# A change to a kernel

A Trainium2 kernel in raw Bass. Each change is traced through the code before it is run; then its result is given, and at the end why.

## The inputs

From the reference program:

~~~python
kernel_name = 'mk_lm_tower_d2_tok_ids768_r4_847d4d'
~~~

The reference program's inputs, by name, type and shape:

~~~text
x: int32 [64, 128]
itok_BS_0_255: int32 [64, 128]
mask_BS_i1_0: int32 [64, 128]
itok_BS_0_511: int32 [64, 128]
L0_tok_word_table: float32 [7500, 192]
L0_tok_demo_table: float32 [64, 192]
L0_tok_posi_table: float32 [128, 192]
L0_tok_seg_table: float32 [2, 192]
L0_tok_ln_gamma: float32 [192]
L0_tok_ln_beta: float32 [192]
L0_attn_Wqkv_w: float32 [576, 192]
L0_attn_Wqkv_b: float32 [576]
L0_attn_Wproj_w: float32 [192, 192]
L0_attn_Wproj_b: float32 [192]
L0_ffn_gate_w: float32 [192, 4]
L0_ffn_gate_b: float32 [4]
L0_ffn_gate_center: float32 [4]
L0_ffn_w1: float32 [4, 192, 768]
L0_ffn_b1: float32 [4, 768]
L0_ffn_w2: float32 [4, 768, 192]
L0_ffn_b2: float32 [4, 192]
L1_attn_W_in: float32 [768, 192]
L1_attn_conv_w: float32 [384, 4]
L1_attn_conv_b: float32 [384]
L1_attn_W_xproj: float32 [44, 384]
L1_attn_W_dt: float32 [384, 12]
L1_attn_b_dt: float32 [384]
L1_attn_A_log: float32 [384, 16]
L1_attn_D_param: float32 [384]
L1_attn_W_out: float32 [192, 384]
L1_ffn_router_w: float32 [192, 8]
L1_ffn_router_b: float32 [8]
L1_ffn_w1: float32 [8, 192, 768]
L1_ffn_b1: float32 [8, 768]
L1_ffn_w2: float32 [8, 768, 192]
L1_ffn_b2: float32 [8, 192]
~~~

## The kernel

This version passes the check below. Parts that the changes do not touch are left out, as marked.

~~~python
from contextlib import ExitStack
import concourse.bass as bass
from concourse import mybir
ALU = mybir.AluOpType
ACT = mybir.ActivationFunctionType
AX = mybir.AxisListType.X
F32 = mybir.dt.float32
BF16 = mybir.dt.bfloat16
I32 = mybir.dt.int32
U32 = mybir.dt.uint32
P = 128
B = 64
C = 192
CR = C - P
G = 4
NG = B // G
TOK = G * P
TG = 2
TT = TG * P
HEADS, HD = 12, 16
RG = 4
HC = HEADS // RG
# ... lines 23 to 25 left out
BIG = 1.0e10
class Phase(ExitStack):
# ... lines 28 to 30 left out
    def sem(self, name):
        self.sems.append(self.enter_context(self.nc.semaphore(name)))
        return self.sems[-1]
    def software(self, K, n):
        return [K.software.pop() for _ in range(n)]
# ... lines 36 to 46 left out
def stand_alone(eng, go):
    eng.sem_inc(go, 1)
class LayerNorm:
    def __init__(self, nc, ctx, name, eps, K):
        self.nc, self.eps, self.const, self.go = nc, eps, K.mhalf, K.go
        sb = lambda n, s: ctx.enter_context(nc.sbuf_tensor(f"{name}_{n}", s, F32))
        sem = lambda n: ctx.sem(f"{name}_{n}")
# ... lines 54 to 59 left out
    def stats(self, dve, g, src):
        for j in range(G):
            dve.bn_stats(self.bn[:, j, :], src(j)).then_inc(self.bn_done, 1)
        for j in range(G):
            dve.wait_ge(self.bn_done, g * G + j + 1)
            stand_alone(dve, self.go)
            dve.bn_aggr(self.mv[:, j, :], self.bn[:, j, :]).then_inc(self.mv_done, 1)
    def rstd(self, pool, g):
        pool.wait_ge(self.mv_done, g * G + G)
        stand_alone(pool, self.go)
        pool.tensor_scalar(self.ve[:, :], self.mv[:, :, 1], self.eps, None, ALU.add).then_inc(self.eps_done, 1)
        pool.wait_ge(self.eps_done, g + 1)
        pool.tensor_tensor(self.rs[:, :], self.ve[:, :], self.const[:, 0:G], ALU.pow).then_inc(self.rs_done, 1)
    def normalise(self, dve, g, src, dst, done):
        dve.wait_ge(self.rs_done, g + 1)
        for j in range(G):
            dve.tensor_scalar(dst(j), src(j), self.mv[:, j, 0:1], self.rs[:, j:j + 1],
                              ALU.subtract, ALU.mult).then_inc(done, 1)
def constants(nc, ctx, A):
    sb = lambda n, s, dt=F32: ctx.enter_context(nc.sbuf_tensor(n, s, dt))
    sem = lambda n: ctx.sem(n)
    K = type("Constants", (), {})()
    K.ident = sb("ident", [P, P])
    K.identb = sb("identb", [P, P], BF16)
# ... lines 84 to 90 stand in the diff
        def _(pool):
            pool.memset(K.ident[:, :], 0.0).then_inc(zeroed, 1)
            pool.memset(K.identb[:, :], 0.0).then_inc(zeroed, 1)
            pool.memset(K.mhalf[:, :], -0.5)
            pool.memset(K.ones[:, :], 1.0)
            pool.wait_ge(zeroed, 2)
            for t in (K.ident, K.identb):
# ... lines 98 to 124 stand in the diff
        zTa, zTb = sb("zTa", [P, TOK]), sb("zTb", [CR + 1, TOK])
        V = [sb(f"V{i}", [P, G, HEADS, 32]) for i in range(2)]
        qT = [sb(f"qT{i}", [P, HC, TOK]) for i in range(2)]
        NE = 8
        mx = sb("mx", [P, NE, HC])
        S = sb("S", [P, NE, HC, P])
        ST = sb("ST", [P, NE, HC, P])
        OT = sb("OT", [P, 2, HC, P])
        ri = sb("ri", [P, 2, HEADS])
        at = sb("at", [P, 2, C])
# ... lines 135 to 144 stand in the diff
        s_sc, s_mx, s_sub, s_exp = sem("scores_ready"), sem("max_ready"), sem("sub_ready"), sem("exp_ready")
        s_pT, s_pTc, s_pv = sem("probsT_ready"), sem("probsT_copied"), sem("pv_ready")
        s_OT, s_O, s_V = sem("heads_copied"), sem("heads_back"), sem("V_cleared")
        s_ri, s_at, s_aT, s_aTc = sem("rowsum_inv"), sem("att_ready"), sem("attT_ready"), sem("attT_copied")
        s_pr, s_out = sem("proj_ready"), sem("res_ready")
        OB, TB, FB = (5, 6), 4, 7
# ... lines 151 to 158 stand in the diff
            (wqp_a[:, :].rearrange("p (h x) -> p h x", x=32)[:, :, 0:HD],
             A["WqkvT"][0:P, 0:C].rearrange("k (h d) -> k h d", d=HD)),
            (wqp_b[0:CR, :].rearrange("p (h x) -> p h x", x=32)[:, :, 0:HD],
             A["WqkvT"][P:C, 0:C].rearrange("k (h d) -> k h d", d=HD)),
            (wqp_b[CR:CR + 1, :].rearrange("p (h x) -> p h x", x=32)[:, :, 0:HD],
             A["bqkv"][0:1, 0:C].rearrange("k (h d) -> k h d", d=HD)),
            (wq_a[:, :], A["WqkvT"][0:P, 0:C]), (wq_b[0:CR, :], A["WqkvT"][P:C, 0:C]),
            (wq_b[CR:CR + 1, :], A["bqkv"][0:1, 0:C]),
# ... lines 167 to 208 stand in the diff
                    j = (u - lag) // RG
                    if j < G and (not isinstance(g, int) or g * G + j >= 0):
                        step(eng, g + j // G if j < 0 else g, j % G if j < 0 else j)
            def unit(step, eng, g, u, lag):
                v = u - lag
                if v < UN and (not isinstance(g, int) or g * UN + v >= 0):
                    step(eng, g - 1 if v < 0 else g, v % UN)
            def front_at(table, steps, eng, g, nxt, i, u):
                for name, at in table.items():
                    if at == u and nxt is not None:
                        steps[name](eng, nxt, 1 - i)
                    elif at == u + UN and not first(g):
                        steps[name](eng, g, i)
            def every_group(eng, body):
                body(eng, 0, 1, 0, range(UN))
                with eng.Fori(0, NG // 2 - 1) as i:
                    body(eng, i * 2 + 1, i * 2 + 2, 1, range(UN))
                    body(eng, i * 2 + 2, i * 2 + 3, 0, range(UN))
                body(eng, NG - 1, None, 1, range(UN + max(LH, LR, LB, LU) + 1))
# ... lines 228 to 246 stand in the diff
                    pool.wait_ge(loaded, 16 * len(WEIGHTS))
                pool.tensor_tensor(xn[:, :, :], xn[:, :, :], gam[:, :].unsqueeze(1).to_broadcast([P, G, C]),
                                   ALU.mult).then_inc(s_gam, 1)
                pool.wait_ge(s_gam, g + 1)
                if not isinstance(g, int) or g > 0:
                    pool.wait_ge(s_h1kept, g)
                pool.tensor_tensor(h1[:, :, :], xn[:, :, :], bet[:, :].unsqueeze(1).to_broadcast([P, G, C]),
                                   ALU.add).then_inc(s_h1, 1)
# ... lines 255 to 290 stand in the diff
                def norm2():
# ... lines 292 to 299 stand in the diff
                s_ps = bank[:, u % RG, 0:HC * P].rearrange("p (c k) -> p c k", c=HC)
                if u >= NE or not isinstance(g, int) or g > 0:
                    dve.wait_ge(s_pT, n - NE + 1)
                dve.reduce_max(mx[:, u % NE, :], s_ps, AX).then_inc(s_mx, 1)
                dve.wait_ge(s_mx, n + 1)
                dve.tensor_tensor(S[:, u % NE, :, :], s_ps,
                                  mx[:, u % NE, :].unsqueeze(2).to_broadcast([P, HC, P]),
                                  ALU.subtract).then_inc(s_sub, 1)
            def dve_norm_att(dve, g, j):
# ... lines 309 to 311 left out
                dve.reciprocal(ri[:, j % 2, :], O[:, :, HD]).then_inc(s_ri, 1)
                dve.wait_ge(s_ri, n + 1)
                if j >= 2 or not isinstance(g, int) or g > 0:
                    dve.wait_ge(s_aT, n - 1)
                dve.tensor_tensor(at[:, j % 2, :].rearrange("p (h d) -> p h d", h=HEADS), O[:, :, 0:HD],
                                  ri[:, j % 2, :].unsqueeze(2).to_broadcast([P, HEADS, HD]),
                                  ALU.mult).then_inc(s_at, 1)
            def dve_residual(dve, g, j):
# ... lines 320 to 323 left out
                hs = H[:, bass.ds(g * G + j, 1), :]
                dve.tensor_tensor(hs, hs, bank[:, OB[j % 2], 256:256 + C].unsqueeze(1), ALU.add).then_inc(s_out, 1)
            def dve_body(dve, g, nxt, i, units):
                front = dve_front(dve, nxt) if nxt is not None else {}
                for u in units:
                    if u < UN:
                        dve_unit(dve, g, u)
                    for step, lag in ((dve_residual, LH), (dve_norm_att, LN)):
                        tile(step, dve, g, u, lag)
                    for name, step in front.items():
                        if DVE_AT[name] == u:
# ... lines 335 to 340 stand in the diff
            def act_loads(act):
                for dst, src in WEIGHTS:
                    act.dma_start(dst, src).then_inc(loaded, 16)
            def act_keep(act, g):
                act.wait_ge(s_h1, g + 1)
                act.copy(H[:, bass.ds(g * G, G), :], h1[:, :, :]).then_inc(s_h1kept, 1)
            def act_zT(act, g, k):
                if k == 0 and (not isinstance(g, int) or g > 0):
                    act.wait_ge(s_qps, g * 5)
                act.wait_ge(s_zTps, g * 2 + k + 1)
                if k == 0:
                    act.copy(zTa[:, :], bank[:, front(g, "zT0"), :]).then_inc(s_zT, 1)
                else:
                    act.copy(zTb[0:CR, :], bank[0:CR, front(g, "zT1"), :]).then_inc(s_zT, 1)
            def act_q(act, g, i, k):
                act.wait_ge(s_qps, g * 5 + k + 1)
                if k < HC:
                    act.copy(qT[i][:, k, :], bank[:, front(g, f"q{k}"), :]).then_inc(s_q, 1)
                else:
                    b = k - HC
                    if isinstance(g, int) and g == 0:
                        act.wait_ge(s_V, 4)
                    act.copy(V[i][:, 2 * b:2 * b + 2, :, 0:HD],
                             bank[:, front(g, f"q{k}"), 0:2 * C].rearrange("p (j h d) -> p j h d", j=2, h=HEADS)).then_inc(s_q, 1)
            def act_exp(act, g, u):
                act.wait_ge(s_sub, g * UN + u + 1)
                act.activation(S[:, u % NE, :, :], S[:, u % NE, :, :], ACT.Exp, scale=HD ** -0.5).then_inc(s_exp, 1)
            def act_pT(act, g, u):
                n = g * UN + u
                act.wait_ge(s_pT, n + 1)
                act.copy(ST[:, u % NE, :, :], bank[:, TB, 0:HC * P].rearrange("p (c k) -> p c k", c=HC)).then_inc(s_pTc, 1)
            def act_OT(act, g, j):
# ... lines 373 to 376 left out
                act.copy(OT[:, j % 2, :, :], bank[:, OB[j % 2], 0:HC * P].rearrange("p (c q) -> p c q", c=HC)).then_inc(s_OT, 1)
# ... lines 378 to 390 left out
            ACT_STEPS = {"keep": lambda act, g, i: act_keep(act, g)}
            ACT_STEPS.update({f"zT{k}": lambda act, g, i, k=k: act_zT(act, g, k) for k in range(2)})
            ACT_STEPS.update({f"q{k}": lambda act, g, i, k=k: act_q(act, g, i, k) for k in range(HC + 2)})
            @block.scalar
            def _(act):
                act_loads(act)
# ... lines 397 to 421 stand in the diff
                for j in range(G):
                    f = front(g, f"zT{k}")
                    o, v = (bank[:, f, j * P:(j + 1) * P], z[:, j, 0:P]) if k == 0 else (bank[0:CR, f, j * P:(j + 1) * P], z[:, j, P:C])
                    mm = pe.transpose(o, v, K.ident[:, :])
                mm.then_inc(s_zTps, 1)
            def pe_q(pe, g, k):
                if k == 0:
                    pe.wait_ge(s_zT, g * 2 + 2)
                    if isinstance(g, int) and g == 0:
                        pe.wait_ge(loaded, 16 * len(WEIGHTS))
                elif not isinstance(g, int) or g > 0:
                    pe.wait_ge(s_q, g * 5 + k)
                if k < HC:
                    o = bank[:, front(g, f"q{k}"), :]
                    pe.matmul(o, wqp_a[:, k * P:(k + 1) * P], zTa[:, :], start=True, stop=False)
                    pe.matmul(o, wqp_b[:, k * P:(k + 1) * P], zTb[:, :], start=False, stop=True).then_inc(s_qps, 1)
                else:
                    for j in (2 * (k - HC), 2 * (k - HC) + 1):
                        o = bank[:, front(g, f"q{k}"), (j % 2) * C:(j % 2 + 1) * C]
                        sl = slice(j * P, (j + 1) * P)
                        pe.matmul(o, zTa[:, sl], wq_a[:, :], start=True, stop=False)
                        mm = pe.matmul(o, zTb[:, sl], wq_b[:, :], start=False, stop=True)
                    mm.then_inc(s_qps, 1)
            def pe_scores(pe, g, j, i):
                n = (g * G + j) * RG
                if j == 0 and isinstance(g, int) and g == 0:
                    pe.wait_ge(s_q, HC + 2)
                elif j == 0:
                    pe.wait_ge(s_q, g * 5 + HC)
# ... lines 451 to 454 left out
                for c in range(HC):
                    for r in range(RG):
                        q = qT[i][32 * r:32 * r + HD, c, j * P:(j + 1) * P]
                        mm = pe.matmul(bank[:, r, c * P:(c + 1) * P], q, q, start=False, stop=(c == HC - 1))
                        if c == HC - 1:
                            mm.then_inc(s_sc, 1)
            def pe_probsT(pe, g, u):
# ... lines 462 to 465 left out
                for c in range(HC):
                    mm = pe.transpose(bank[:, TB, c * P:(c + 1) * P], S[:, u % NE, c, :], K.ident[:, :])
                mm.then_inc(s_pT, 1)
            def pe_pv(pe, g, j, i):
                n = g * G + j
                pe.wait_ge(s_pTc, n * RG + RG)
                if j % 2 == 0:
                    pe.wait_ge(s_q, g * 5 + HC + j // 2 + 1)
                if j >= 2 or not isinstance(g, int) or g > 0:
                    pe.wait_ge(s_out, n - 1)
                for c in range(HC):
                    for r in range(RG):
                        mm = pe.matmul(bank[32 * r:32 * r + 32, OB[j % 2], c * P:(c + 1) * P], V[i][:, j, RG * c + r, :],
                                       ST[:, (j * RG + r) % NE, c, :], start=True, stop=True)
                mm.then_inc(s_pv, 1)
            def pe_O(pe, g, j):
                pe.wait_ge(s_OT, g * G + j + 1)
                for c in range(HC):
                    mm = pe.transpose(bank[:, OB[j % 2], c * P:(c + 1) * P], OT[:, j % 2, c, :], K.ident[:, :])
                mm.then_inc(s_O, 1)
# ... lines 486 to 488 left out
                pe.transpose(bank[0:CR, OB[j % 2], P:2 * P], at[:, j % 2, P:C], K.ident[:, :]).then_inc(s_aT, 1)
            def pe_proj(pe, g, j):
                n = g * G + j
                pe.wait_ge(s_aTc, 2 * n + 2)
                o = bank[:, OB[j % 2], 256:256 + C]
# ... lines 494 to 500 stand in the diff
                for u in units:
                    if u < UN and u % RG == 0:
                        pe_scores(pe, g, u // RG, i)
                    tile(lambda pe, g, j: pe_pv(pe, g, j, i if u >= LV else 1 - i), pe, g, u, LV)
                    tile(pe_O, pe, g, u, LO)
                    tile(pe_aT, pe, g, u, LA)
                    tile(pe_proj, pe, g, u, LR)
                    if u < UN:
                        front_at(PE_AT, PE_STEPS, pe, g, nxt, i, u)
                    unit(pe_probsT, pe, g, u, LT)
            @block.tensor
            def _(pe):
                for step in PE_STEPS.values():
                    step(pe, 0, 0)
                every_group(pe, pe_body)
def expert_tiles_of(E, top):
    rows = top * B * P
    NF = -(-(rows - E * (TOK - 1)) // TOK)
    NS = (rows - NF * TOK + E * (TT - 1)) // TT
    assert NF % 2 == 1 and (NF + NS) % 2 == 0
    return NF, NF + NS, NF * G + NS * TG
def expert_phase(nc, name, A, H, bank, K, E, top, center, Zd, Y, out=None):
# ... lines 523 to 525 left out
        sb = lambda n, s, dt=F32: ctx.enter_context(nc.sbuf_tensor(f"{name}_{n}", s, dt))
# ... lines 527 to 538 left out
def router_pass(nc, name, A, H, bank, K, E, Zd, L):
    with Phase(nc) as ctx:
        sb = lambda n, s, dt=F32: ctx.enter_context(nc.sbuf_tensor(f"{name}r_{n}", s, dt))
        sem = lambda n: ctx.sem(f"{name}r_{n}")
# ... lines 543 to 548 left out
        loaded, ones = sem("loaded"), sem("ones")
# ... lines 550 to 555 left out
        def pairs(eng, body):
# ... lines 557 to 560 left out
        with nc.Block() as block:
            @block.sync
            def _(sp):
                for dst, src in ((gw_a[:, :], A[name + "_gate"][0:P, :]), (gw_b[0:CR, :], A[name + "_gate"][P:C, :]),
                                 (gw_b[CR:CR + 1, :], A[name + "_gate_b"])):
                    sp.dma_start(dst, src).then_inc(loaded, 16)
                def body(i, first, last):
                    for b in two:
                        g = i * 2 + b
                        sp.wait_ge(s_z, g * G + G)
                        sp.dma_start(Zv[:, bass.ds(g * G, G), :], z[b][:, :, :]).then_inc(s_kept[b], 16)
# ... lines 572 to 601 left out
            def _(act):
# ... lines 603 to 613 left out
                def keep(i, b):
                    g = i * 2 + b
                    act.wait_ge(s_lg, g + 1)
                    act.copy(L[:, :, bass.ds(g * G, G)], bank[:, 3 * b + 2, 0:G * E].rearrange("p (j e) -> p e j", j=G)).then_inc(s_L, 1)
# ... lines 618 to 631 left out
            def _(pe):
                def transposes(i, b, first):
# ... lines 634 to 637 left out
                    for j in range(G):
                        mm = pe.transpose(bank[:, 3 * b, j * P:(j + 1) * P], z[b][:, j, 0:P], K.ident[:, :])
                    mm.then_inc(s_zTps, 1)
                    for j in range(G):
                        mm = pe.transpose(bank[0:CR, 3 * b + 1, j * P:(j + 1) * P], z[b][:, j, P:C], K.ident[:, :])
                    mm.then_inc(s_zTps, 1)
# ... lines 644 to 650 left out
                def back(i, b):
                    pe.wait_ge(s_lTc, i * 2 + b + 1)
                    stand_alone(pe, K.go)
                    for j in range(G):
                        mm = pe.transpose(bank[:, 3 * b + 2, j * E:(j + 1) * E], lgT[b][:, j * P:(j + 1) * P], K.ident[0:E, 0:E])
                    mm.then_inc(s_lg, 1)
# ... lines 657 to 665 left out
                pe.wait_ge(loaded, 48)
# ... lines 667 to 670 left out
def routing(nc, name, A, bank, K, E, top, center, NF, NT, NJ, L, posf, wgt, ex_i):
    with Phase(nc) as ctx:
        sb = lambda n, s, dt=F32: ctx.enter_context(nc.sbuf_tensor(f"{name}q_{n}", s, dt))
        sem = lambda n: ctx.sem(f"{name}q_{n}")
# ... lines 675 to 694 left out
        s_tri, s_row, s_cen = sem("tri_zeroed"), sem("rows_ready"), sem("center_in")
# ... lines 696 to 698 left out
        with nc.Block() as block:
            @block.gpsimd
            def _(pool):
                pool.memset(tri[:, :], 1.0).then_inc(s_tri, 1)
                pool.iota(irow[:, :], pattern=[[1, 64]], base=0, channel_multiplier=0).then_inc(s_tri, 1)
                pool.wait_ge(s_tri, 2)
                pool.affine_select(out=tri[:, :], in_=tri[:, :], compare_op=ALU.is_gt, fill=0.0, base=0,
                                   pattern=[[1, P]], channel_multiplier=-1).then_inc(s_row, 1)
                pool.tensor_copy(row[:, :], irow[:, :]).then_inc(s_row, 1)
            if center:
                @block.sync
                def _(sp):
                    sp.dma_start(cen[:, :], A[center].partition_broadcast(P)).then_inc(s_cen, 16)
# ... lines 712 to 717 left out
            def _(pe):
                pe.wait_ge(s_all, 1)
                pe.wait_ge(s_row, 2)
                a = Aall[:, :, :].rearrange("p e t -> p (e t)")
                pe.matmul(bank[:, 0, 0:E * B], tri[:, :], a, start=True, stop=True)
                pe.matmul(bank[:, 1, 0:E * B], K.ones[:, :], a, start=True, stop=True).then_inc(s_rank, 1)
            @block.vector
            def _(dve):
                done = [0]
                def step(ins):
                    done[0] += 1
                    ins.then_inc(s_step, 1)
                    dve.wait_ge(s_step, done[0])
                dve.wait_ge(s_row, 2)
# ... lines 732 to 800 left out
def slot_rows(nc, name, bank, K, top, NH, posf, row_i, home_i):
    with Phase(nc) as ctx:
        sb = lambda n, s, dt=F32: ctx.enter_context(nc.sbuf_tensor(f"{name}v_{n}", s, dt))
        sem = lambda n: ctx.sem(f"{name}v_{n}")
        NC, two = top * B, range(2)
        W, NB = 8, top * B // 8
# ... lines 807 to 819 left out
        with nc.Block() as block:
            @block.gpsimd
            def _(pool):
                pool.iota(line_i[:, :], pattern=[[1, max(P, NH)]], base=0, channel_multiplier=0).then_inc(s_lines, 1)
                pool.iota(val_i[:, :, :], pattern=[[1, top], [top * P, B]], base=1, channel_multiplier=top).then_inc(s_lines, 1)
                pool.iota(spare_i[:, :], pattern=[[P, NH]], base=top * B * P, channel_multiplier=1).then_inc(s_lines, 1)
# ... lines 826 to 830 left out
            def _(dve):
# ... lines 832 to 840 left out
                for i in range(NB):
# ... lines 842 to 844 left out
                    dve.tensor_tensor(at_hi[b][:, :, :], line[:, 0:NH].unsqueeze(1).to_broadcast([P, W, NH]),
                                      hi[:, part].unsqueeze(2).to_broadcast([P, W, NH]), ALU.is_equal).then_inc(s_hi, 1)
                    dve.tensor_tensor(at_lo[b][:, :, :], line[:, 0:P].unsqueeze(1).to_broadcast([P, W, P]),
                                      lo[:, part].unsqueeze(2).to_broadcast([P, W, P]), ALU.is_equal).then_inc(s_lo, 1)
                done = [0]
                def step(ins):
                    done[0] += 1
                    ins.then_inc(s_end, 1)
                    dve.wait_ge(s_end, done[0])
# ... lines 854 to 872 left out
            def _(pe):
                for i in range(NB):
                    b = i % 2
                    pe.wait_ge(s_lo, i + 1)
                    for w in range(W):
                        pe.wait_ge(s_mark, i * W + w + 1)
                        mm = pe.matmul(bank[:, 0, 0:NH], at_lo[b][:, w, :], marked[b][:, w, :], start=(i == 0 and w == 0), stop=(i == NB - 1 and w == W - 1))
                    mm.then_inc(s_sum, 1)
def expert_tiles(nc, name, A, bank, K, NF, NT, ex_i, row_i, home_i, Zd, Y):
    with Phase(nc) as ctx:
        sb = lambda n, s, dt=F32: ctx.enter_context(nc.sbuf_tensor(f"{name}t_{n}", s, dt))
        sem = lambda n: ctx.sem(f"{name}t_{n}")
# ... lines 885 to 900 left out
        s_row, s_home = sem("row_ready"), sem("home_ready")
# ... lines 902 to 909 left out
        YB = (5, 6)
# ... lines 911 to 922 left out
        with nc.Block() as block:
            @block.sync
            def _(sp):
                def load(i, b, w):
# ... lines 927 to 930 left out
                    sp.dma_start(w1a[b][:, :], W1[bass.ds(e, 1), 0:P, :].rearrange("a k n -> k (a n)")).then_inc(s_w[b], 16)
                    for f in two:
                        sp.dma_start(w1b[b][f * CR:(f + 1) * CR, :].rearrange("k (m n) -> k m n", n=P),
                                     W1[bass.ds(e, 1), P:C, :].rearrange("a k (m f n) -> k (a m) f n", f=2, n=P)[:, :, f, :]).then_inc(s_w[b], 16)
                    sp.dma_start(b1[b][:, :], B1[bass.ds(e, 1), :, :].rearrange("a p m -> p (a m)")).then_inc(s_w[b], 16)
# ... lines 936 to 1029 left out
            def _(pe):
                def transposes(i, b, w):
# ... lines 1032 to 1035 left out
                    for j in range(w):
                        mm = pe.transpose(bank[:, 0, j * P:(j + 1) * P], x[b][:, j, 0:P], K.ident[:, :])
                    mm.then_inc(s_xTps, 1)
                    for j in range(w):
                        mm = pe.transpose(bank[0:CR, 1, j * P:(j + 1) * P], x[b][:, j, P:C], K.ident[:, :])
# ... lines 1041 to 1054 left out
                def second(i, b, w):
                    s = i * 2 + b
                    pe.wait_ge(s_gelu, s * HK + HK)
                    for j in range(w):
                        if j >= 2 or not (isinstance(i, int) and i == 0 and b == 0):
                            pe.wait_ge(s_y, cols(s, w) + j - 1)
                        for m in range(HK):
                            mm = pe.matmul(bank[:, YB[j % 2], 0:C], h[b][:, m, j * P:(j + 1) * P], w2[b][:, m, :],
# ... lines 1063 to 1082 left out
def combine(nc, name, H, top, wgt, Y, out):
    NR = 4
    with Phase(nc) as ctx:
        sb = lambda n, s, dt=F32: ctx.enter_context(nc.sbuf_tensor(f"{name}c_{n}", s, dt))
        sem = lambda n: ctx.sem(f"{name}c_{n}")
# ... lines 1088 to 1093 left out
        with nc.Block() as block:
# ... lines 1095 to 1113 left out
            def _(dve):
                def add(i, b):
# ... lines 1116 to 1129 left out
DC, NS, TAPS, R = 3, 16, 4, 12
PB, PD, PJ = 64, 96, 44
def mamba_weights(nc, ctx, A):
    sb = lambda n, s, dt=F32: ctx.enter_context(nc.sbuf_tensor(f"m_{n}", s, dt))
    W = type("MambaWeights", (), {})()
# ... lines 1135 to 1140 left out
    W.loaded = ctx.sem("m_loaded")
# ... lines 1142 to 1157 left out
def mamba_phase(nc, A, H, bank, K, Y, BCd, W):
    with Phase(nc) as ctx:
        sb = lambda n, s, dt=F32: ctx.enter_context(nc.sbuf_tensor(f"m_{n}", s, dt))
        sem = lambda n: ctx.sem(f"m_{n}")
# ... lines 1162 to 1173 left out
        NB = 7
# ... lines 1175 to 1184 left out
        bdt, Ac, Dp, wo, loaded = W.bdt, W.Ac, W.Dp, W.wo, W.loaded
# ... lines 1186 to 1202 left out
        NX, AHEAD, LAG = 8, 2, 3
# ... lines 1204 to 1220 left out
        def later(g, d=0):
# ... lines 1222 to 1238 left out
        def chain(g, d, norm=True, first=False):
            s = g * 2 + d
            gl = g + d
            hh = lambda j: H[:, bass.ds(gl * G + j, 1), :].rearrange("p a c -> p (a c)")
            deep = not isinstance(g, int) or g > 0
            front = lambda c: (NB, 0, 1)[c] if first else NB
# ... lines 1245 to 1253 left out
            def dve_rows(dve, i):
                hs = H[:, bass.ds(gl * G + 2 * i, 2), :]
                dve.wait_ge(s_copied, gl * 2 + i + 1)
                dve.tensor_tensor(hs, bank[:, 6, 0:2 * C].rearrange("p (j c) -> p j c", j=2), hs, ALU.add).then_inc(s_added, 1)
# ... lines 1258 to 1261 left out
            def pool_rstd(pool):
# ... lines 1263 to 1265 left out
                pool.tensor_tensor(mrs[:, :], ln.mv[:, :, 0], ln.rs[:, :], ALU.mult).then_inc(s_mrs, 1)
                pool.wait_ge(s_mrs, gl * 2 + 1)
                stand_alone(pool, K.go)
                pool.tensor_scalar(mrs[:, :], mrs[:, :], -1.0, None, ALU.mult).then_inc(s_mrs, 1)
            def act_norm(act):
                act.wait_ge(s_mrs, gl * 2 + 2)
                for j in range(G):
                    act.activation(z[:, j, :], hh(j), ACT.Identity, bias=mrs[:, j:j + 1], scale=ln.rs[:, j:j + 1]).then_inc(s_z, 1)
            def pe_zT(pe, i):
# ... lines 1275 to 1281 left out
                for j in range(G):
                    o, v = (bank[:, front(i), j * P:(j + 1) * P], z[:, j, 0:P]) if i == 0 else (bank[0:CR, front(i), j * P:(j + 1) * P], z[:, j, P:C])
                    mm = pe.transpose(o, v, K.ident[:, :])
                mm.then_inc(s_zTps, 1)
            def act_zT(act, i):
# ... lines 1287 to 1289 left out
                if i == 0:
                    act.copy(zTa[:, :], bank[:, front(i), :]).then_inc(s_zT, 1)
                else:
                    act.copy(zTb, bank[0:CR, front(i), :]).then_inc(s_zT, 1)
            def pe_x(pe, c):
# ... lines 1295 to 1300 left out
                pe.matmul(bank[:, front(c), :], win_b[:, m], zTb, start=False, stop=True).then_inc(s_xps, 1)
            def act_x(act, c):
# ... lines 1303 to 1305 left out
                act.copy(xp[:, c, :, TAPS - 1:TAPS - 1 + P], seqs(bank[:, front(c), :])).then_inc(s_xp, 1)
            def pe_gate(pe, c):
# ... lines 1308 to 1313 left out
                pe.matmul(bank[:, front(c), :], win_b[:, m], zTb, start=False, stop=True).then_inc(s_zps, 1)
            def act_gate(act, c):
# ... lines 1316 to 1318 left out
                act.copy(gz[:, c, :], bank[:, front(c), :]).then_inc(s_zc, 1)
            def pe_conv(pe, c):
# ... lines 1321 to 1326 left out
                for k in range(TAPS):
                    o = k if d == 0 else 2 * (TAPS - 1) - k
                    mm = pe.matmul(bank[:, front(c), :], dg[:, c, k, :], xp[:, c, :, o:o + P], start=(k == 0), stop=(k == TAPS - 1))
                mm.then_inc(s_cvps, 1)
            def act_conv(act, c):
# ... lines 1332 to 1335 left out
                act.activation(xc[d][:, c, :], bank[:, front(c), :], ACT.Identity, bias=cb[:, c:c + 1]).then_inc(s_cv, 1)
# ... lines 1337 to 1343 left out
            def pe_proj(pe):
# ... lines 1345 to 1349 left out
                for c in range(DC):
                    mm = pe.matmul(bank[PB:PB + PJ, NB, :], wx[:, c, :], xc[d][:, c, :], start=(c == 0), stop=(c == DC - 1))
                mm.then_inc(s_pjps, 1)
# ... lines 1353 to 1358 left out
            def pe_dt(pe, c):
# ... lines 1360 to 1363 left out
                pe.matmul(bank[:, front(c), :], wdt[:, c * P:(c + 1) * P], low[PD:PD + R, :], start=True, stop=True).then_inc(s_dtps, 1)
            def act_abs(act, c):
# ... lines 1366 to 1372 left out
                act.activation(e[d][:, c, :], bank[:, front(c), :], ACT.Abs, bias=bdt[:, c:c + 1]).then_inc(s_abs, 1)
                act.activation(r[:, c, :], bank[:, front(c), :], ACT.Relu, bias=bdt[:, c:c + 1]).then_inc(s_abs, 1)
# ... lines 1375 to 1389 left out
            def pe_sp(pe, c):
# ... lines 1391 to 1394 left out
                for k, t in enumerate((r, e[d], w1[d], lw)):
                    mm = pe.matmul(bank[:, front(c), :], K.ident[:, :], t[:, c, :], start=(k == 0), stop=(k == 3))
                mm.then_inc(s_spps, 1)
            def act_sp(act, c):
                act.wait_ge(s_spps, s * DC + c + 1)
                act.copy(dt[d][:, c, :], bank[:, front(c), :]).then_inc(s_sp, 1)
            def dve_u(dve, c):
                dve.wait_ge(s_sp, s * DC + c + 1)
                dve.tensor_tensor(u[d][:, c, :], bank[:, front(c), :], xc[d][:, c, :], ALU.mult).then_inc(s_u, 1)
# ... lines 1404 to 1445 left out
        def pe_sum(pe, g, d, n, c):
# ... lines 1447 to 1450 left out
            mm = pe.matmul(bank[:, c, :], K.ident[:, :], xh[n % NX][:, c, :], start=False, stop=(d == 1 and n == NS - 1))
            mm.then_inc(s_red, 1)
        def pe_out(pe, g, i):
# ... lines 1454 to 1459 left out
            for j in (2 * i, 2 * i + 1):
                for c in range(DC):
                    mm = pe.matmul(bank[:, NB, (j % 2) * C:(j % 2 + 1) * C], ys[:, c, j * P:(j + 1) * P],
                                   wo[:, c, :], start=(c == 0), stop=(c == DC - 1))
            mm.then_inc(s_ops, 1)
# ... lines 1465 to 1476 left out
        def dve_scan(dve, g, d, p):
# ... lines 1478 to 1489 left out
            dve.tensor_tensor_scan(o, bank[:, 3 + p % 3, way], xh[n % NX][:, c, way], 0.0, ALU.mult, ALU.add).then_inc(s_h, 1)
        def dve_read(dve, g, d, p):
# ... lines 1492 to 1497 left out
            dve.tensor_tensor(xh[n % NX][:, c, :], bank[:, 6, :], Cb[q % RC][:, n % QN, :], ALU.mult).then_inc(s_prv, 1)
        def pool_read(pool, g, d, n):
# ... lines 1500 to 1505 left out
            pool.tensor_tensor(v, v, Cb[q % RC][:, n % QN, :].unsqueeze(1).to_broadcast([P, DC, TOK]), ALU.mult).then_inc(s_prp, 1)
        def pool_dBx(pool, g, d, n):
# ... lines 1508 to 1515 left out
            pool.tensor_tensor(xh[n % NX][:, :, :], u[d][:, :, :], Bb[q % RB][:, n % QN, :].unsqueeze(1).to_broadcast([P, DC, TOK]),
                               ALU.mult).then_inc(s_dBx, 1)
        def dve_y(dve, g, c):
# ... lines 1519 to 1521 left out
            dve.tensor_tensor(ys[:, c, :], bank[:, c, :], gz[:, c, :], ALU.mult).then_inc(s_gy, 1)
        def dve_out(dve, g, i):
            dve.wait_ge(s_ops, g * 2 + i + 1)
            hs = H[:, bass.ds(g * G + 2 * i, 2), :]
            dve.scalar_tensor_tensor(hs, bank[:, NB, 0:2 * C].rearrange("p (j c) -> p j c", j=2), 0.5, hs,
                                     ALU.mult, ALU.add).then_inc(s_out, 1)
        def sp_rows(sp, g):
# ... lines 1529 to 1531 left out
            sp.dma_start(z[:, :, :], rows[:, bass.ds(g * G, G), :]).then_inc(s_got, 16)
# ... lines 1533 to 1536 left out
        def sp_in(sp, t, done, lo, d, q):
            rows = BCd[d, lo + q * QN:lo + (q + 1) * QN, :].rearrange("n t -> (n t)")
            sp.dma_start(t[q % len(t)][:, :, :].rearrange("p n t -> p (n t)"), rows.partition_broadcast(P)).then_inc(done[q % len(t)], 16)
# ... lines 1540 to 1554 left out
        def sums_at(carry):
            plan, done = [], -LAG * DC
# ... lines 1557 to 1568 left out
        def slot(eng, name, g, d, steps, main, last):
# ... lines 1570 to 1591 left out
        with nc.Block() as block:
# ... lines 1593 to 1651 left out
            def _(sp):
# ... lines 1653 to 1679 left out
                with sp.Fori(1, NG - 1) as g:
                    group(g, False)
                group(NG - 1, True)
def tower(nc, A, out, upto=4):
    with Phase(nc) as ctx:
        H = ctx.enter_context(nc.sbuf_tensor("H", [P, B, C], F32))
        bank = ctx.enter_context(nc.psum_tensor("bank", [P, 8, 512], F32))
        K = constants(nc, ctx, A)
        Z0, Z1 = (nc.dram_tensor(f"rows_z{k}", (B * P, C), F32).ap() for k in range(2))
# ... lines 1689 to 1695 stand in the diff
            mamba_phase(nc, A, H, bank, K, Y0, BCd, W)
        if upto > 3:
            expert_phase(nc, "f1", A, H, bank, K, E1, 2, None, Z1, Y1, out)
            return
        stored = ctx.sem("out_stored")
        with nc.Block() as block:
            @block.sync
            def _(sp):
                sp.dma_start(out.rearrange("(t p) c -> p t c", p=P), H[:, :, :]).then_inc(stored, 16)
                sp.wait_ge(stored, 16)
def layout(inputs):
    import numpy as np
# ... lines 1708 to 1715 stand in the diff
        "WqkvT": c(g("L0_attn_Wqkv_w").T), "bqkv": c(g("L0_attn_Wqkv_b").reshape(1, -1)),
        "WprojT": c(g("L0_attn_Wproj_w").T), "bproj": c(g("L0_attn_Wproj_b").reshape(1, -1)),
        "f0_gate": c(g("L0_ffn_gate_w")), "f0_gate_b": c(g("L0_ffn_gate_b").reshape(1, -1)),
        "f0_center": c(g("L0_ffn_gate_center")),
        "f0_w1": c(g("L0_ffn_w1")), "f0_b1": c(g("L0_ffn_b1").reshape(-1, HK, P).transpose(0, 2, 1)), "f0_w2": c(g("L0_ffn_w2")), "f0_b2": c(g("L0_ffn_b2")),
        "m_WinT": c(g("L1_attn_W_in").T), "m_conv_w": c(g("L1_attn_conv_w")), "m_conv_b": c(g("L1_attn_conv_b").reshape(-1, P).T),
        "m_WxT": c(g("L1_attn_W_xproj").T), "m_WdtT": c(g("L1_attn_W_dt").T), "m_b_dt": c(g("L1_attn_b_dt").reshape(-1, P).T),
        "m_A_log": c(g("L1_attn_A_log")), "m_D": c(g("L1_attn_D_param").reshape(-1, P).T), "m_WoutT": c(g("L1_attn_W_out").T),
        "f1_gate": c(g("L1_ffn_router_w")), "f1_gate_b": c(g("L1_ffn_router_b").reshape(1, -1)),
        "f1_w1": c(g("L1_ffn_w1")), "f1_b1": c(g("L1_ffn_b1").reshape(-1, HK, P).transpose(0, 2, 1)), "f1_w2": c(g("L1_ffn_w2")), "f1_b2": c(g("L1_ffn_b2")),
    }
def kernel(**inputs):
# ... lines 1728 to 1732 left out
    A = {n: nc.dram_tensor(n, a.shape, mybir.dt.from_np(a.dtype), kind="ExternalInput").ap() for n, a in arrays.items()}
    out = nc.dram_tensor("out", (B * P, C), F32, kind="ExternalOutput").ap()
# ... lines 1735 to 1737 left out
~~~

## The check

Each version is built for the chip and then run in the instruction-level simulator with its race detector on. The run must end, and the outputs must be finite and agree with the reference within bounds. A version can fail by a data race, a semaphore race, a deadlock, NaN or inf, wrong values, a read of memory that it has not written, or a refusal by the build. The simulator fills memory that was never written with NaN and refuses most reads of bytes that still belong to an earlier tile. The race detector takes semaphore waits and drains, with what follows from them, as order. Queue order serves between TensorE's matmuls and transposes, except in the row-tile case below; on another engine it does not order a compute instruction's write after an earlier compute instruction's read, whatever the distance. It also counts as data races, when nothing orders them, two engines on one PSUM bank and 32-partition quadrant, reads included; two matmuls from different row tiles of one tiling mode into one bank and quadrant; and two Pool instructions in which different Q7 cores both read or both write the same 16 partitions, the cores being counted from each operand's start partition. A wait on an engine's compute instruction covers its earlier compute instructions. Most reads of SBUF or PSUM bytes last written under another tensor's name are refused, padding included.

## Change 1, to the kernel above

~~~diff
--- before.py
+++ after.py
@@ -84,7 +84,7 @@
     K.mhalf = sb("mhalf", [P, G])
     K.ones = sb("ones", [P, P])
     K.go = sem("stand_alone")
-    K.software = [sem(f"software_dma{b}") for b in range(12)]
+    K.software = [sem(f"software_dma{b}") for b in range(18)]
     zeroed, made = sem("const_zeroed"), sem("const_made")
     with nc.Block() as block:
         @block.gpsimd
@@ -98,27 +98,19 @@
                 pool.affine_select(out=t[:, :], in_=t[:, :], compare_op=ALU.not_equal, fill=1.0, base=0,
                                    pattern=[[-1, P]], channel_multiplier=1)
     return K
-def attention_phase(nc, A, H, bank, K):
+def attention_phase(nc, A, H, bank, K, pairs):
     with Phase(nc) as ctx:
         sb = lambda n, s, dt=F32: ctx.enter_context(nc.sbuf_tensor(n, s, dt))
         sem = lambda n: ctx.sem(n)
-        posi_t = sb("posi_t", [P, C])
-        ds_t = sb("ds_t", [66, C])
+        HALF = P // 2
+        demo_t, seg_t, both_t = sb("demo_t", [P, C]), sb("seg_t", [P, C]), sb("both_t", [P, C])
         gam, bet = sb("gam", [P, C]), sb("bet", [P, C])
         wqp_a, wqp_b = sb("wqp_a", [P, HC * P]), sb("wqp_b", [CR + 1, HC * P])
         wq_a, wq_b = sb("wq_a", [P, C]), sb("wq_b", [CR + 1, C])
         wo_a, wo_b = sb("wo_a", [P, C]), sb("wo_b", [CR + 1, C])
         mask = sb("mask", [P, HC, P], BF16)
-        col_i = sb("col_i", [P, 2], I32)
-        col = sb("col", [P, 2])
-        mul3 = sb("mul3", [66, 1])
-        ids_w = sb("ids_w", [P, B], I32)
-        idx = sb("idx", [P, G], I32)
-        pid = sb("pid", [P, TOK], I32)
-        did = sb("did", [66, TOK], I32)
-        oh_p, oh_d = sb("oh_p", [P, TOK]), sb("oh_d", [66, TOK])
-        word = sb("word", [P, G, C])
-        emb = sb("emb", [P, G, C])
+        ids = sb("ids", [P, 3, B], I32)
+        seg_w = sb("seg_w", [P, B], I32)
         xn = sb("xn", [P, G, C])
         h1 = sb("h1", [P, G, C])
         z = sb("z", [P, G, C])
@@ -135,10 +127,10 @@
         aTa, aTb = sb("aTa", [P, 2, P]), sb("aTb", [CR + 1, 2, P])
         ln_e = LayerNorm(nc, ctx, "ln_e", 1e-12, K)
         ln_a = LayerNorm(nc, ctx, "ln_a", 1e-5, K)
-        loaded, cleared, mul3_set = sem("a_loaded"), sem("a_cleared"), sem("mul3_set")
-        s_idw, tables = sem("a_word_ids"), sem("a_tables")
-        s_ids, s_idx, s_word = sem("ids_in"), sem("idx_ready"), *ctx.software(K, 1)
-        s_onehot, s_embps, s_emb = sem("onehot_ready"), sem("embps_ready"), sem("emb_ready")
+        loaded, cleared = sem("a_loaded"), sem("a_cleared")
+        s_idw, s_idp, s_idd, s_pair_ids = sem("word_ids"), sem("posi_ids"), sem("demo_seg_ids"), sem("pair_ids_ready")
+        tables, s_both, s_pairs = sem("a_tables"), sem("both_ready"), sem("pairs_out")
+        s_first, s_row = ctx.software(K, G), ctx.software(K, 3)
         s_xn, s_gam, s_h1, s_h1kept = sem("xn_ready"), sem("gamma_done"), sem("h1_ready"), sem("h1_kept")
         s_z, s_zTps, s_zT = sem("z_ready"), sem("zTps_ready"), sem("zT_ready")
         s_qps, s_q = sem("qps_ready"), sem("q_ready")
@@ -151,8 +143,8 @@
         UN = G * RG
         LE, LT, LU, LV = 3, 4, 5, 9
         LC, LO, LN, LA, LB, LR, LH = 9, 10, 12, 14, 14, 15, 15
-        PE_AT = {"emb0": 2, "emb1": 3, "zT0": 10, "zT1": 11, "q0": 11, "q1": 12, "q2": 13, "q3": 14, "q4": 15}
-        DVE_AT = {"onehots": 0, "emb0": 2, "emb1": 3, "stats1": 3, "norm1": 4, "stats2": 7, "norm2": 8}
+        PE_AT = {"zT0": 10, "zT1": 11, "q0": 11, "q1": 12, "q2": 13, "q3": 14, "q4": 15}
+        DVE_AT = {"stats1": 3, "norm1": 4, "stats2": 7, "norm2": 8}
         ACT_AT = {"keep": 10, "zT0": 10, "zT1": 11, "q0": 12, "q1": 12, "q2": 13, "q3": 14, "q4": 15}
         WEIGHTS = (
             (gam[:, :], A["ln_gamma"].partition_broadcast(P)), (bet[:, :], A["ln_beta"].partition_broadcast(P)),
@@ -167,42 +159,33 @@
             (wo_a[:, :], A["WprojT"][0:P, :]), (wo_b[0:CR, :], A["WprojT"][P:C, :]),
             (wo_b[CR:CR + 1, :], A["bproj"]),
         )
-        BANKS = {"emb0": 7, "emb1": 0, "zT0": 1, "zT1": 2, "q0": 3, "q1": 7, "q2": 0, "q3": 1, "q4": 2}
+        BANKS = {"zT0": 1, "zT1": 2, "q0": 3, "q1": 7, "q2": 0, "q3": 1, "q4": 2}
         front = lambda g, name: BANKS[name] if isinstance(g, int) and g == 0 else FB
-        def ids_front(sp, g):
-            if not isinstance(g, int) or g > 0:
-                sp.wait_ge(s_onehot, g * 2)
-            sl = bass.ds(g * TOK, TOK)
-            sp.dma_start(pid[:, :], A["ids_posi"][sl].partition_broadcast(P)).then_inc(s_ids, 16)
-            sp.dma_start(did[0:64, :], A["ids_demo"][sl].partition_broadcast(64)).then_inc(s_ids, 16)
-            sp.dma_start(did[64:66, :], A["ids_seg"][sl].partition_broadcast(2)).then_inc(s_ids, 16)
         with nc.Block() as block:
             @block.gpsimd
             def _(pool):
                 pool.memset(wqp_a[:, :], 0.0).then_inc(cleared, 1)
                 pool.memset(wqp_b[:, :], 0.0).then_inc(cleared, 1)
                 pool.memset(mask[:, :, :], 0.0).then_inc(cleared, 1)
-                pool.iota(col_i[:, :], pattern=[[0, 2]], base=0, channel_multiplier=1).then_inc(cleared, 1)
-                pool.wait_ge(cleared, 4)
+                pool.wait_ge(cleared, 3)
                 pool.affine_select(out=mask[:, :, :], in_=mask[:, :, :], compare_op=ALU.is_ge,
-                                   fill=-4.0 * BIG, base=0, pattern=[[0, HC], [-1, P]], channel_multiplier=1).then_inc(cleared, 1)
-                pool.wait_ge(cleared, 5)
-                pool.iota(col_i[64:128, 1:2], pattern=[[0, 1]], base=0, channel_multiplier=1).then_inc(cleared, 1)
-                pool.wait_ge(cleared, 6)
-                pool.tensor_copy(col[:, :], col_i[:, :])
+                                   fill=-4.0 * BIG, base=0, pattern=[[0, HC], [-1, P]], channel_multiplier=1)
             @block.vector
             def _(dve):
-                dve.memset(mul3[:, :], 3.0).then_inc(mul3_set, 1)
                 dve.memset(zTb[CR:CR + 1, :], 1.0)
                 dve.memset(aTb[CR:CR + 1, :, :], 1.0)
-                dve.wait_ge(mul3_set, 1)
-                dve.memset(mul3[64:66, :], 1.0)
             @block.sync
             def _(sp):
-                sp.dma_start(ids_w[:, :], A["ids_wordT"]).then_inc(s_idw, 16)
-                ids_front(sp, 0)
-                for dst, src in ((posi_t[:, :], A["posi_table"]), (ds_t[0:64, :], A["demo_table"]), (ds_t[64:66, :], A["seg_table"])):
+                sp.dma_start(ids[:, 0, :], A["ids_wordT"]).then_inc(s_idw, 16)
+                sp.dma_start(ids[:, 1, :], A["ids_posiT"]).then_inc(s_idp, 16)
+                for dst, src in (
+                    (demo_t[0:HALF, :], A["demo_table"]), (demo_t[HALF:P, :], A["demo_table"]),
+                    (seg_t[0:HALF, :], A["seg_table"][0:1, :].rearrange("a c -> (a c)").partition_broadcast(HALF)),
+                    (seg_t[HALF:P, :], A["seg_table"][1:2, :].rearrange("a c -> (a c)").partition_broadcast(HALF)),
+                ):
                     sp.dma_start(dst, src).then_inc(tables, 16)
+                sp.dma_start(ids[:, 2, :], A["ids_demoT"]).then_inc(s_idd, 16)
+                sp.dma_start(seg_w[:, :], A["ids_segT"]).then_inc(s_idd, 16)
         with nc.Block() as block:
             def tile(step, eng, g, u, lag):
                 if (u - lag) % RG == 0:
@@ -228,19 +211,33 @@
             first = lambda g: isinstance(g, int) and g == 0
             @block.sync
             def _(sp):
-                with sp.Fori(1, NG) as g:
-                    ids_front(sp, g)
-            def pool_front(pool, g):
-                if not isinstance(g, int) or g > 0:
-                    pool.wait_ge(s_emb, g * 2)
-                if isinstance(g, int) and g == 0:
-                    pool.wait_ge(s_idw, 16)
-                pool.tensor_copy(idx[:, :], ids_w[:, bass.ds(g * G, G)]).then_inc(s_idx, 1)
-                pool.wait_ge(s_idx, g + 1)
+                sp.wait_ge(s_both, 1)
+                sp.dma_start(pairs, both_t[:, :]).then_inc(s_pairs, 16)
+            TABLES = (A["word_table"], A["posi_table"], pairs)
+            def fetch(pool, t, slot, done):
+                pool.indirect_dma_start(H[:, slot, :], None, TABLES[t], bass.IndirectOffsetOnAxis(ids[:, t, slot:slot + 1].bitcast(U32), 0),
+                                        compute_op=ALU.add if t else ALU.bypass).then_inc(done, 16)
+            def fetch_group(pool, t, g):
+                if g >= NG:
+                    return
+                if t:
+                    pool.wait_ge(s_row[t - 1], (2 if t == 1 and g == 1 else g) * G * 16)
+                if t == 2 and g > 1:
+                    pool.wait_ge(s_row[2], (g - 1) * G * 16)
                 stand_alone(pool, K.go)
                 for j in range(G):
-                    pool.indirect_dma_start(word[:, j, :], None, A["word_table"],
-                                            bass.IndirectOffsetOnAxis(idx[:, j:j + 1].bitcast(U32), 0)).then_inc(s_word, 16)
+                    fetch(pool, t, g * G + j, s_row[t])
+            def fetch_first(pool):
+                for t, (ready, n) in enumerate(((s_idw, 1), (s_idp, 1), (s_pairs, 1))):
+                    pool.wait_ge(ready, 16 * n)
+                    if t == 2:
+                        pool.wait_ge(s_pair_ids, 1)
+                    for j in range(G):
+                        if t:
+                            pool.wait_ge(s_first[j], 16 * t)
+                        stand_alone(pool, K.go)
+                        fetch(pool, t, j, s_first[j])
+            def pool_front(pool, g):
                 ln_e.rstd(pool, g)
                 pool.wait_ge(s_xn, g * G + G)
                 if isinstance(g, int) and g == 0:
@@ -255,36 +252,29 @@
                 ln_a.rstd(pool, g)
             @block.gpsimd
             def _(pool):
+                fetch_first(pool)
                 pool_front(pool, 0)
-                with pool.Fori(1, NG) as g:
+                fetch_group(pool, 0, 1)
+                fetch_group(pool, 0, 2)
+                fetch_group(pool, 1, 1)
+                for g in range(1, NG):
+                    fetch_group(pool, 2, g)
+                    fetch_group(pool, 1, g + 1)
+                    fetch_group(pool, 0, g + 2)
                     pool_front(pool, g)
             def dve_front(dve, g):
                 later = not isinstance(g, int) or g > 0
-                def onehots():
-                    dve.wait_ge(s_ids, g * 48 + 48)
+                hh = lambda j: H[:, bass.ds(g * G + j, 1), :].rearrange("p a c -> p (a c)")
+                def stats1():
                     if later:
-                        dve.wait_ge(s_embps, g * 2)
-                    dve.tensor_scalar(oh_p[:, :], pid[:, :], col[:, 0:1], None, ALU.is_equal).then_inc(s_onehot, 1)
-                    dve.tensor_scalar(oh_d[:, :], did[:, :], col[0:66, 1:2], mul3[:, :], ALU.is_equal,
-                                      ALU.mult).then_inc(s_onehot, 1)
-                    if not later:
-                        for v in V:
-                            dve.memset(v[:, :, :, :], 0.0).then_inc(s_V, 1)
-                        dve.wait_ge(s_V, 2)
-                        for v in V:
-                            dve.memset(v[:, :, :, HD:HD + 1], 1.0).then_inc(s_V, 1)
-                def embed(b):
-                    if b == 0:
-                        dve.wait_ge(s_word, g * 64 + 64)
-                    dve.wait_ge(s_embps, g * 2 + b + 1)
-                    dve.tensor_tensor(emb[:, 2 * b:2 * b + 2, :],
-                                      bank[:, front(g, f"emb{b}"), 0:2 * C].rearrange("p (j c) -> p j c", j=2),
-                                      word[:, 2 * b:2 * b + 2, :], ALU.add).then_inc(s_emb, 1)
-                def stats1():
-                    dve.wait_ge(s_emb, g * 2 + 2)
-                    ln_e.stats(dve, g, lambda j: emb[:, j, :])
+                        dve.wait_ge(s_row[2], g * G * 16)
+                    else:
+                        for done in s_first:
+                            dve.wait_ge(done, 48)
+                    stand_alone(dve, K.go)
+                    ln_e.stats(dve, g, hh)
                 def norm1():
-                    ln_e.normalise(dve, g, lambda j: emb[:, j, :], lambda j: xn[:, j, :], s_xn)
+                    ln_e.normalise(dve, g, hh, lambda j: xn[:, j, :], s_xn)
                 def stats2():
                     dve.wait_ge(s_h1, g + 1)
                     ln_a.stats(dve, g, lambda j: h1[:, j, :])
@@ -292,8 +282,7 @@
                     if later:
                         dve.wait_ge(s_zTps, g * 2)
                     ln_a.normalise(dve, g, lambda j: h1[:, j, :], lambda j: z[:, j, :], s_z)
-                return {"onehots": onehots, "emb0": lambda: embed(0), "emb1": lambda: embed(1),
-                        "stats1": stats1, "norm1": norm1, "stats2": stats2, "norm2": norm2}
+                return {"stats1": stats1, "norm1": norm1, "stats2": stats2, "norm2": norm2}
             def dve_unit(dve, g, u):
                 n = g * UN + u
                 dve.wait_ge(s_sc, n + 1)
@@ -335,6 +324,15 @@
                             step()
             @block.vector
             def _(dve):
+                dve.wait_ge(tables, 64)
+                dve.scalar_tensor_tensor(both_t[:, :], demo_t[:, :], 3.0, seg_t[:, :], ALU.mult, ALU.add).then_inc(s_both, 1)
+                dve.wait_ge(s_idd, 32)
+                dve.scalar_tensor_tensor(ids[:, 2, :], seg_w[:, :], float(HALF), ids[:, 2, :], ALU.mult, ALU.add).then_inc(s_pair_ids, 1)
+                for v in V:
+                    dve.memset(v[:, :, :, :], 0.0).then_inc(s_V, 1)
+                dve.wait_ge(s_V, 2)
+                for v in V:
+                    dve.memset(v[:, :, :, HD:HD + 1], 1.0).then_inc(s_V, 1)
                 for step in dve_front(dve, 0).values():
                     step()
                 every_group(dve, dve_body)
@@ -397,25 +395,11 @@
                 for step in ACT_STEPS.values():
                     step(act, 0, 0)
                 every_group(act, act_body)
-            def pe_embed(pe, g, b):
-                if b == 0:
-                    pe.wait_ge(s_onehot, g * 2 + 2)
-                    if not isinstance(g, int) or g > 0:
-                        pe.wait_ge(s_q, g * 5)
-                    else:
-                        pe.wait_ge(tables, 48)
-                elif not isinstance(g, int) or g > 0:
-                    pe.wait_ge(s_emb, g * 2 + 1)
-                for j in (2 * b, 2 * b + 1):
-                    o = bank[:, front(g, f"emb{b}"), (j % 2) * C:(j % 2 + 1) * C]
-                    sl = slice(j * P, (j + 1) * P)
-                    pe.matmul(o, oh_p[:, sl], posi_t[:, :], start=True, stop=False)
-                    mm = pe.matmul(o, oh_d[:, sl], ds_t[:, :], start=False, stop=True)
-                mm.then_inc(s_embps, 1)
             def pe_zT(pe, g, k):
                 if k == 0:
                     pe.wait_ge(s_z, g * G + G)
-                    pe.wait_ge(s_emb, g * 2 + 2)
+                    if not isinstance(g, int) or g > 0:
+                        pe.wait_ge(s_q, g * 5)
                 elif not isinstance(g, int) or g > 0:
                     pe.wait_ge(s_zT, g * 2 + 1)
                 stand_alone(pe, K.go)
@@ -494,7 +478,6 @@
                 pe.matmul(o, aTa[:, j % 2, :], wo_a[:, :], start=True, stop=False)
                 pe.matmul(o, aTb[:, j % 2, :], wo_b[:, :], start=False, stop=True).then_inc(s_pr, 1)
             PE_STEPS = {}
-            PE_STEPS.update({f"emb{k}": lambda pe, g, i, k=k: pe_embed(pe, g, k) for k in range(2)})
             PE_STEPS.update({f"zT{k}": lambda pe, g, i, k=k: pe_zT(pe, g, k) for k in range(2)})
             PE_STEPS.update({f"q{k}": lambda pe, g, i, k=k: pe_q(pe, g, k) for k in range(HC + 2)})
             def pe_body(pe, g, nxt, i, units):
@@ -1689,7 +1672,8 @@
         Y0, Y1 = (nc.dram_tensor(f"rows_y{k}", (top * B * P + expert_tiles_of(E, top)[2] * P, C), F32).ap()
                   for k, (E, top) in enumerate(((E0, 1), (E1, 2))))
         BCd = nc.dram_tensor("BC_rows", (2, 32, TOK), F32).ap()
-        attention_phase(nc, A, H, bank, K)
+        pairs = nc.dram_tensor("demo_seg_rows", (P, C), F32).ap()
+        attention_phase(nc, A, H, bank, K, pairs)
         if upto > 1:
             W = mamba_weights(nc, ctx, A)
             expert_phase(nc, "f0", A, H, bank, K, E0, 1, "f0_center", Z0, Y0)
@@ -1708,8 +1692,8 @@
     g = lambda n: np.asarray(inputs[n])
     c = np.ascontiguousarray
     return {
-        "ids_wordT": c(g("x").T), "ids_posi": c(g("itok_BS_0_511").reshape(-1)),
-        "ids_demo": c(g("itok_BS_0_255").reshape(-1)), "ids_seg": c(g("mask_BS_i1_0").reshape(-1)),
+        "ids_wordT": c(g("x").T), "ids_posiT": c(g("itok_BS_0_511").T),
+        "ids_demoT": c(g("itok_BS_0_255").T), "ids_segT": c(g("mask_BS_i1_0").T),
         "word_table": c(g("L0_tok_word_table")), "demo_table": c(g("L0_tok_demo_table")),
         "posi_table": c(g("L0_tok_posi_table")), "seg_table": c(g("L0_tok_seg_table")),
         "ln_gamma": c(g("L0_tok_ln_gamma")), "ln_beta": c(g("L0_tok_ln_beta")),
~~~

### Trace

1. Hunks in order.
 - Constants: `K.software` grows from 12 to 18 semaphores.
 - Attention signature and buffers: `posi_t`, `ds_t`, `col`, `mul3`, `idx`, `pid`, `did`, `oh_*`, `word`, `emb` go. `demo_t`, `seg_t`, `both_t`, `ids`, `seg_w` come.
 - Semaphores: `s_first` (4) and `s_row` (3) from the software list; `s_idp`, `s_idd`, `s_pair_ids`, `s_both`, `s_pairs` new; the one-hot and embed ones go.
 - Schedules and `BANKS`: the emb entries go.
 - First block: fewer Pool and DVE constants, and new SP loads.
 - SP in the second block: stores `both_t` to `pairs`.
 - Pool: gathers straight into `H` with accumulate; its loop becomes Python `range(1, NG)`.
 - DVE: builds `both_t` and the pair ids, clears `V`, and reads `H` in `stats1`/`norm1`.
 - PE: `pe_embed` goes; `pe_zT` k=0 waits on `s_q`.
 - Tower and layout: DRAM `pairs` of [128,192]; transposed id arrays.

2. Software semaphores. Attention took 1 of 12, leaving 11. It now takes G+3 = 7 of 18, leaving 11. Later pops are served as before. Six more stay live in later phases; their declarations are partly left out, so the total cannot be formed.

3. Space. `word` and `emb` (3072 bytes each), `pid`, `did`, `oh_p`, `oh_d` (2048 each) go. The new tiles are three of 768, one of 768 and one of 256. SBUF shrinks.

4. The pair table. `tables` gets four DMAs, 64, and DVE waits 64. Row r<64 is 3·demo[r]+seg[0]; row 64+r is 3·demo[r]+seg[1]. The old product used 3.0 for demo rows and 1.0 for seg rows, the same sum. The index is `seg_w`·64 + demo, after `s_idd` 32 (two DMAs), at most 127 if the ids fit the tables. The in-place int32 result is small enough for the fp32 ALU to be exact. Both instructions have SBUF inputs starting at partition 0.

5. Do the ids suit a gather? The one-hot form gave zero for an id past 127 or 63, while a gather would go out of bounds or fetch a wrong row. The names carry 0_511 and 0_255, but the drawn ranges are not shown. The old loads fix the tables at 128, 64 and 2 rows. This stays a residual risk, with no printed value to make it a fault. Layout: the old column j·128+p of group g was sequence 4g+j, position p; the new `ids[p, t, 4g+j]` from the transposed array is the same element.

6. First gathers. t=0 waits `s_idw` 16 and writes slots 0..3, each raising its own `s_first[j]` to 16. t=1 waits `s_idp` 16 and `s_first[j]` 16, then adds, reaching 32. t=2 waits `s_pairs` 16, `s_pair_ids` 1 and `s_first[j]` 32, reaching 48. The Trainium skill's DMA page says an accumulate reads its destination and writes it later, so the earlier DMA's semaphore must be waited on; every add has that. `pairs` in DRAM is written after `s_both` and read after `s_pairs`.

7. Steady gathers.
 - `(0,1)` and `(0,2)` put 128 on `s_row[0]`. `(1,1)` waits 2·64 = 128, so no mix of the two groups can satisfy it early. `s_row[1]` becomes 64.
 - g=1: `(2,1)` waits `s_row[1]` 64, `s_row[2]` becomes 64; `(1,2)` waits `s_row[0]` 128, `s_row[1]` becomes 128; `(0,3)` makes `s_row[0]` 192.
 - g=2: `(2,2)` waits `s_row[1]` 128 and `s_row[2]` 64; `(1,3)` waits 192 with exactly 192 issued; `(0,4)` makes 256.
 - g=8: `(2,8)` waits 512 on `s_row[1]` with 512 issued, and 448 on `s_row[2]`; `(1,9)` waits 576 on `s_row[0]` with 576 issued.
 - g=15: `(2,15)` waits 960 on `s_row[1]`, fed by groups 1..15 = 960; the calls for 16 and 17 return.

8. Can DVE's `s_row[2]` wait mix groups? For g=1 it needs 64, and group 2 issues only after Pool's `s_row[2]` wait of 64. Each count is therefore reached by all four DMAs of its group before the next group begins.

9. `H` hazards. DVE reads group g after 64g (group 0 after four 48s). `norm1` reads `H`, then `s_xn`, Pool, `s_h1`, and only then does `act_keep` overwrite the rows. Residuals touch earlier groups' slots, and prefetch touches slots nobody has used. The first write of each slot is the bypass gather, so no add meets unwritten bytes.

10. Removed waits, DVE side. Was `s_embps` the order between `norm2(g-1)` reading `ln_a.mv` and `stats2(g)` writing it? It did serve. It remains ordered: PE `zT(g-1)` waits `s_z`, scores of g-1 come later on PE, and `dve_unit` at u=0 of that body waits `s_sc`, before `stats2` at u=7. For `ln_e.mv`, `stats2(g-1)` waited on `s_h1`, which follows `s_xn`. `xn` reuse has that same `s_h1`. `h1` reuse: Pool waits `mv_done` of `stats1(g)`, issued after `norm2(g-1)`, plus `s_h1kept`.

11. PE and PSUM. In the prologue zT0/zT1 use banks 1 and 2, q0 3, q1 7, q2 0; q3 and q4 return to 1 and 2 after `pe_q` k=0 waited `s_zT` 2. Later all sit in bank 7: zT0 waits `s_q` 5g, so q4's reader is done; zT1 waits `s_zT` 2g+1; q0 waits 2g+2; qk waits `s_q` 5g+k. Scores of group 0 in banks 0..3 wait `s_q` 5. No two engines meet in one bank.

12. `V`. Clears give `s_V` 2, ones give 4, and `act_q` waits 4 in the prologue for group 0. Moving them ahead of `stats1` loses no wait.

13. Deadlock. DVE produces `s_both` and `s_pair_ids` before waiting `s_first`; SP waits only `s_both`; Pool's gathers have no wait of their own on attention results. Pool issues group 1's gathers before `pool_front(1)`, and DVE body 0 needs `s_row[2]` 64. The order is acyclic.

14. First block. `cleared` has three increments and a wait of 3. The closing `affine_select` carries no increment, as with the identity setup, and the end of its own block separates it from users. The DVE memsets left there touch disjoint bytes and need no wait. Indirect and accumulating DMAs are issued from Pool, which the Trainium skill's DMA page names as the engine for both.

15. Weighing: no printed line fails. The riskiest access is the chained accumulate into `H` with group-shared semaphores; it is closed by `(2 if t == 1 and g == 1 else g) * G * 16` and the `s_row[2]` wait. The id ranges and the left-out semaphore totals remain as small doubts. The version is expected to pass.

Verdict before the run: it passes the check (chance of passing: 85 in 100).

### Result

The version passed the check.

## Why change 1 passed

A near version failed with a semaphore race:

~~~text
SemaphoreRace: Pool (I-222) waits for semaphore $114 software_dma13 >= 64, which can be met by Pool (I-198) (incremented it to 16), Pool (I-201) (incremented it to 32), Pool (I-204) (incremented it to 48), Pool (I-207) (incremented it to 64) and also by Pool (I-211) (incremented it to 80), Pool (I-214) (incremented it to 96), Pool (I-217) (incremented it to 112), Pool (I-220) (incremented it to 128): on hardware the wait may pass after either.
~~~

From that version to this one:

~~~diff
--- before.py
+++ after.py
@@ -222,7 +222,7 @@
                     return
                 if t:
-                    pool.wait_ge(s_row[t - 1], g * G * 16)
-                if t == 2:
-                    pool.wait_ge(s_row[2], (g - 1) * G * 16) if g > 1 else None
+                    pool.wait_ge(s_row[t - 1], (2 if t == 1 and g == 1 else g) * G * 16)
+                if t == 2 and g > 1:
+                    pool.wait_ge(s_row[2], (g - 1) * G * 16)
                 stand_alone(pool, K.go)
                 for j in range(G):
~~~

The easiest place to break is the wait of `fetch_group(pool, 1, 1)` on `s_row[0]`. Pool first issues `fetch_group(pool, 0, 1)` and `fetch_group(pool, 0, 2)`, which together give eight increments of 16, 128 in all. The accumulate into group 1's rows of `H` must not start before the bypass gathers have landed.

The near version waited for `g * G * 16`, which is 64. Its message names `software_dma13 >= 64`, which four gathers can meet (16 to 64) while four others also count on that semaphore (80 to 128). `K.software` has 18 entries and `s_first` pops 17 to 14, so 13 is `s_row[0]`. This version waits for `(2 if t == 1 and g == 1 else g) * G * 16`, here 128, which is everything issued so far.

From then on each wait on `s_row[0]` and `s_row[1]` equals what has been issued: `(1,2)` waits 128 of 128, `(1,3)` waits 192 of 192, `(2,1)` waits 64 of 64. On `s_row[2]`, `if t == 2 and g > 1` holds back the next group until the last is counted. The near version had that wait too, written differently.

The deciding rule is in the message, and the Trainium skill's DMA page agrees: when DMAs in flight share a semaphore, a later one's engine completions can fill the count.

On a chip. No chip run of this version is shown, and a pass in the simulator leaves that open.

The trace in hindsight. The forecast was right. Step 7 decided it: 128 issued on `s_row[0]` against a wait of 2·64, with the later waits recounted as 128, 192, 512, 576 and 960, all correct. Step 8 closes the matching DVE wait on `s_row[2]`. The pass settles the doubt of step 5 for the drawn ids, since an id outside the tables would have gone out of bounds or given wrong values; ids outside that draw are not run. It also settles step 2's unseen semaphore total, because the build succeeded.

To carry over. When prefetching gathers share one semaphore across groups, compare each wait at the first trips with the total already issued on it. If a later group is already issued, and was not held back until the earlier group had been counted, the smaller count does not prove that the earlier group has landed.
